# Gated graph attention plus graph convolution, residual and layer norm

A Trainium2 kernel in raw Bass, and a series of changes to it. Each change is traced through the code, then its result is given.

The kernel splits `x` and the two weight matrices into high and low float32r parts and handles 26 row tiles, each in six chunks of adjacency columns. The scalar engine computes the attention exponentials and copies adjacency blocks into `adj_r`. The vector engine masks and splits the exponentials, and the tensor engine accumulates `z1` and `z2`, turns the scaled sums and projects them. GpSimd builds the constants, the low weight parts and the normalisation moments. Before the tile loop, `w_sa_t` and `x` pass through four slots of `work`, which the two weight matrices use during tile 0, and the first 18 adjacency blocks build `z2` for tiles 0 and 1; every hand-over between engines or queues is a counted semaphore.

## The reference

~~~python
import numpy as np
import jax
import jax.numpy as jnp
def _softmax(x, axis=-1):
    return jax.nn.softmax(x, axis=axis)
def _gelu(x):
    return jax.nn.gelu(x, approximate=True)
def _silu(x):
    return jax.nn.silu(x)
def _sigmoid(x):
    return jax.nn.sigmoid(x)
def _layernorm(x, axis=-1, eps=1e-5):
    m = jnp.mean(x, axis=axis, keepdims=True)
    v = jnp.var(x, axis=axis, keepdims=True)
    return (x - m) / jnp.sqrt(v + eps)
def _scatter_add(tgt, idx, src, axis=0):
    return tgt.at[idx].add(src)
def _segment_sum(src, seg, n):
    return jax.ops.segment_sum(src, seg, n)
kernel_name = 'mk_adj_resnorm_d1_adj_512_d124f0'
def setup_inputs(seed: int = 0):
    np.random.seed(seed)
    _w = jnp.asarray
    def _rec_inputs():
        import jax
        import jax.numpy as jnp
        _gk = jax.random.key(seed)
        x = -0.0005963 + 1.001 * jax.random.normal(jax.random.fold_in(_gk, 1), (3327, 512), jnp.float32)
        _w = (1.0 + jnp.arange(3327, dtype=jnp.float32)) ** -0.5
        _w = _w / _w.mean()
        _pij = jnp.clip(0.00480914 * _w[:, None] * _w[None, :], 0.0, 1.0)
        _a = jax.random.uniform(jax.random.fold_in(_gk, 2), (3327, 3327)) < _pij
        _af = _a.astype(jnp.float32)
        adj = _af
        return x, adj
    x, adj = _rec_inputs()
    def _L0_gnn_setup():
        import jax, jax.numpy as jnp
        import numpy as np
        N = 6144
        D_IN = 512
        D_OUT = 512
        DENSITY = 0.005
        key = jax.random.key(seed)
        ks = jax.random.split(key, 12)
        x = jax.random.normal(ks[0], (N, D_IN), dtype=jnp.float32)
        adj_a = (jax.random.uniform(ks[1], (N, N)) < DENSITY).astype(jnp.float32)
        adj_b = (jax.random.uniform(ks[2], (N, N)) < DENSITY).astype(jnp.float32)
        W_sa = jax.random.normal(ks[3], (D_IN, D_OUT), dtype=jnp.float32) * (1.414 / np.sqrt(D_IN + D_OUT))
        a_sa = jax.random.normal(ks[4], (1, 2 * D_OUT), dtype=jnp.float32) * (1.414 / np.sqrt(1 + 2 * D_OUT))
        stdv = 1.0 / np.sqrt(D_OUT)
        W_gcnb = jax.random.uniform(ks[5], (D_IN, D_OUT), minval=-stdv, maxval=stdv, dtype=jnp.float32)
        b_gcnb = jax.random.uniform(ks[6], (D_OUT,), minval=-stdv, maxval=stdv, dtype=jnp.float32)
        s = 1.0 / np.sqrt(2 * D_IN)
        Wa = jax.random.uniform(ks[7], (1, 2 * D_IN), minval=-s, maxval=s, dtype=jnp.float32)
        ba = jax.random.uniform(ks[8], (1,), minval=-s, maxval=s, dtype=jnp.float32)
        Wb = jax.random.uniform(ks[9], (1, 2 * D_IN), minval=-s, maxval=s, dtype=jnp.float32)
        bb = jax.random.uniform(ks[10], (1,), minval=-s, maxval=s, dtype=jnp.float32)
        return {'x': x, 'adj_a': adj_a, 'adj_b': adj_b, 'W_sa': W_sa, 'a_sa': a_sa, 'W_gcnb': W_gcnb, 'b_gcnb': b_gcnb, 'Wa': Wa, 'ba': ba, 'Wb': Wb, 'bb': bb}
    _L0_gnn_all = _L0_gnn_setup()
    _L0_gnn_in = {k: v for k, v in _L0_gnn_all.items() if k in ('W_sa', 'a_sa', 'W_gcnb', 'b_gcnb', 'Wa', 'ba', 'Wb', 'bb', )}
    del _L0_gnn_all
    return {
        "x": x,
        "adj": adj,
        "L0_gnn_W_sa": _L0_gnn_in["W_sa"],
        "L0_gnn_a_sa": _L0_gnn_in["a_sa"],
        "L0_gnn_W_gcnb": _L0_gnn_in["W_gcnb"],
        "L0_gnn_b_gcnb": _L0_gnn_in["b_gcnb"],
        "L0_gnn_Wa": _L0_gnn_in["Wa"],
        "L0_gnn_ba": _L0_gnn_in["ba"],
        "L0_gnn_Wb": _L0_gnn_in["Wb"],
        "L0_gnn_bb": _L0_gnn_in["bb"],
    }
def reference(x, adj, L0_gnn_W_sa, L0_gnn_a_sa, L0_gnn_W_gcnb, L0_gnn_b_gcnb, L0_gnn_Wa, L0_gnn_ba, L0_gnn_Wb, L0_gnn_bb):
    import jax
    import jax.numpy as jnp
    def _L0_gnn_ref(x, adj_a, adj_b, W_sa, a_sa, W_gcnb, b_gcnb, Wa, ba, Wb, bb):
        import jax, jax.numpy as jnp
        import numpy as np
        N = 6144
        D_IN = 512
        D_OUT = 512
        DENSITY = 0.005
        type_sum_a = adj_a @ x
        type_sum_b = adj_b @ x
        attn_a = jax.nn.sigmoid(jnp.concatenate([type_sum_a, x], axis=1) @ Wa.T + ba)
        attn_b = jax.nn.sigmoid(jnp.concatenate([type_sum_b, x], axis=1) @ Wb.T + bb)
        h = x @ W_sa
        Hd = h.shape[1]
        s_left = h @ a_sa[0, :Hd]
        s_right = h @ a_sa[0, Hd:]
        scores = s_left[:, None] + s_right[None, :]
        e = jnp.where(adj_a != 0, jnp.exp(-jax.nn.leaky_relu(scores, 0.01)), 0.0)
        attn = e / (jnp.sum(e, axis=1, keepdims=True) + 1e-05)
        x_a = attn @ h
        x_b = adj_b @ (x @ W_gcnb) + b_gcnb
        return jax.nn.sigmoid(attn_a * x_a + attn_b * x_b)
    x = _layernorm(x + _L0_gnn_ref(x, adj, adj, L0_gnn_W_sa, L0_gnn_a_sa, L0_gnn_W_gcnb, L0_gnn_b_gcnb, L0_gnn_Wa, L0_gnn_ba, L0_gnn_Wb, L0_gnn_bb), axis=-1)
    return x
_drawn_inputs = setup_inputs
def setup_inputs(seed=0):
    import zlib
    import numpy as np
    out = dict(_drawn_inputs(seed))
    spreads = {}
    factors = {'L0_gnn_a_sa': 3.283, 'L0_gnn_b_gcnb': 21.63, 'L0_gnn_Wa': 3.196}
    for name, (base, spread) in spreads.items():
        noise = np.random.default_rng([zlib.crc32(name.encode()), seed]).standard_normal(out[name].shape)
        drawn = base * np.exp(spread * noise) if base else spread * noise
        out[name] = jnp.asarray(drawn.astype(out[name].dtype))
    for name, factor in factors.items():
        out[name] = (out[name] * factor).astype(out[name].dtype)
    return out
~~~

## The kernel

This version passes the check below.

~~~python
from contextlib import ExitStack
import concourse.bass as bass
from concourse import mybir
ALU = mybir.AluOpType
ACT = mybir.ActivationFunctionType
AX_X = mybir.AxisListType.X
F32 = mybir.dt.float32
F32R = mybir.dt.float32r
BF16 = mybir.dt.bfloat16
P = 128
SLOPE = 0.01
EPS_ATTN = 1e-5
EPS_NORM = 1e-5
RING = 3
E_RING = 2
STAGES = 4
def chunks_of(tiles):
    sizes = [5, 4, 4, 5, 4, 4]
    assert sum(sizes) == tiles and len(sizes) % RING == 0 and len(sizes) % E_RING == 0
    return [(sum(sizes[:c]), n) for c, n in enumerate(sizes)]
def groups_of(tiles):
    sizes = [3] * 8 + [2]
    assert sum(sizes) == tiles and 2 * len(sizes) % RING == 0
    return [(sum(sizes[:g]), n) for g, n in enumerate(sizes)]
def adj_resnorm_kernel(nc, x, adj_t, w_sa, w_sa_t, a_sa, w_gcnb, b_gcnb, wa, ba, wb, bb, out):
    TILES, _, D = x.shape
    KT = D // P
    CHUNKS = chunks_of(TILES)
    NC = len(CHUNKS)
    GROUPS = groups_of(TILES)
    EARLY = 2 * len(GROUPS)
    LAST = TILES - 1
    STAGED_X, STAGED_W = KT, KT + TILES
    assert TILES % 2 == 0
    with ExitStack() as ctx:
        def sb(name, shape, dt=F32):
            return ctx.enter_context(nc.sbuf_tensor(name, shape, dt))
        def psum(name, shape):
            return ctx.enter_context(nc.psum_tensor(name, shape, F32))
        def sem(name):
            return ctx.enter_context(nc.semaphore(name))
        x_hi = sb("x_hi", [P, TILES, D], F32R)
        x_lo = sb("x_lo", [P, TILES, D], F32R)
        w_hi = sb("w_hi", [P, 2, KT, D], F32R)
        w_lo = sb("w_lo", [P, 2, KT, D], F32R)
        width = [CHUNKS[s][1] for s in range(RING)]
        adj = [sb(f"adj{s}", [P, width[s], P]) for s in range(RING)]
        adj_r = [sb(f"adj_r{s}", [P, width[s], P], F32R) for s in range(RING)]
        e_hi = [sb(f"e_hi{s}", [P, width[s], P], F32R) for s in range(RING)]
        e_lo = [sb(f"e_lo{s}", [P, width[s], P], F32R) for s in range(RING)]
        e_raw = [sb(f"e_raw{s}", [P, max(width), P]) for s in range(E_RING)]
        esum = sb("esum", [P, 2, NC, P])
        zt_hi = sb("zt_hi", [P, 2, D], F32R)
        zt_lo = sb("zt_lo", [P, 2, D], F32R)
        work = sb("work", [P, STAGES, D])
        stage = [work[:, n, :] for n in range(STAGES)]
        zs = work[:, 0:2, :]
        y = [work[:, 2, :], work[:, 3, :]]
        x_row = sb("x_row", [P, D])
        work_a = x_row[:, :].rearrange("p (k m) -> p k m", k=KT)
        product = sb("product", [P, D], BF16)
        v_l = sb("v_l", [P, D])
        v_r = sb("v_r", [P, D])[:, :]
        w_gate = sb("w_gate", [P, 2, 2, D])
        bias_row = v_r
        ident = sb("ident", [P, P])
        ones = sb("ones", [P, P])
        diag = sb("diag", [P, P])
        l_row = sb("l_row", [P, 2, P])
        r_col = sb("r_col", [P, TILES])
        r_neg = sb("r_neg", [P, TILES])
        a_col = sb("a_col", [P, 2, KT])
        gate_bias = sb("gate_bias", [P, 2])
        row_cols = sb("row_cols", [P, 2, 3])
        held_cols = sb("held_cols", [P, 3])
        gate_z = sb("gate_z", [P, 2])
        denom = sb("denom", [P, 2, 4])
        gates = sb("gates", [P, 2, 2])
        inverse = sb("inverse", [P, 2])
        row_w = sb("row_w", [P, 2])
        alpha = sb("alpha", [P, 2])
        stats = sb("stats", [P, 2, 6])
        factor = sb("factor", [P, 8])
        scratch = sb("scratch", [P, 16])
        norm = sb("norm", [P, 2, 2])
        z1 = [psum(f"z1_{n}", [P, D]) for n in range(2)]
        z2 = [psum(f"z2_{n}", [P, D]) for n in range(2)]
        zt = [psum(f"zt_{n}", [P, D]) for n in range(2)]
        proj = psum("proj", [P, D])
        misc = psum("misc", [P, D])
        l_psum = misc[:, 0:P]
        den_psum = misc[:, P:P + 1]
        staged = [sem(f"staged{n}") for n in range(STAGES)]
        vectors = sem("vectors")
        a_loaded = sem("a_loaded")
        bias_loaded = sem("bias_loaded")
        adj_loaded = [sem(f"adj_loaded{s}") for s in range(RING)]
        stored = [sem(f"stored{n}") for n in range(2)]
        ident_zero, ident_ready = sem("ident_zero"), sem("ident_ready")
        ones_ready = sem("ones_ready")
        a_spread, v_summed, v_ready = sem("a_spread"), sem("v_summed"), sem("v_ready")
        w_hi_ready, w_lo_ready = sem("w_hi_ready"), sem("w_lo_ready")
        x_hi_ready, r_dot, r_ready, x_lo_ready = sem("x_hi_ready"), sem("r_dot"), sem("r_ready"), sem("x_lo_ready")
        bias_neg = sem("bias_neg")
        cols_held = sem("cols_held")
        row_joined, row_dots, diag_ready = sem("row_joined"), sem("row_dots"), sem("diag_ready")
        l_spread, l_ready = sem("l_spread"), sem("l_ready")
        relu_done, exp_done, adj_r_ready = sem("relu_done"), sem("exp_done"), sem("adj_r_ready")
        masked, e_hi_ready, e_lo_ready, esum_ready = sem("masked"), sem("e_hi_ready"), sem("e_lo_ready"), sem("esum_ready")
        adj_r_used, parts_used, den_ready = sem("adj_r_used"), sem("parts_used"), sem("den_ready")
        z_dots, gate_exp = sem("z_dots"), sem("gate_exp")
        gate_denoms, gates_ready = sem("gate_denoms"), sem("gates_ready")
        denoms, inverses, alpha_ready, zs_ready = sem("denoms"), sem("inverses"), sem("alpha_ready"), sem("zs_ready")
        zt_ready, zt_hi_ready, zt_lo_ready = sem("zt_ready"), sem("zt_hi_ready"), sem("zt_lo_ready")
        proj_ready, u_ready, tanh_ready = sem("proj_ready"), sem("u_ready"), sem("tanh_ready")
        y_steps, stats_ready = sem("y_steps"), sem("stats_ready")
        factor_ready, moment_steps, norm_ready, y_ready = (sem(n) for n in ("factor_ready", "moment_steps",
                                                                            "norm_ready", "y_ready"))
        block = ctx.enter_context(nc.Block())
        def since(eng, s, value):
            if not isinstance(value, int) or value > 0:
                eng.wait_ge(s, value)
        def for_tiles(eng, tile, start=0):
            for t in range(start, 2):
                tile(t, t)
            with eng.Fori(1, TILES // 2 - 1) as pair:
                tile(pair * 2, 0)
                tile(pair * 2 + 1, 1)
            tile(LAST - 1, 0)
        def piece(t, c):
            return t * NC + (EARLY + c + (NC if last(t) else 0))
        def copied(t, c):
            return t * NC + (EARLY - 2 * NC + c)
        def adj_landed(eng, base, c):
            eng.wait_ge(adj_loaded[c % RING], base + (c // RING + 1) * 16)
        def loads_before(t, again=True):
            return t * (NC // RING * 16) + (EARLY // RING + (NC // RING if last(t) and again else 0)) * 16
        def first(t):
            return isinstance(t, int) and t == 0
        def last(t):
            return isinstance(t, int) and t == LAST
        def has_older(t):
            return not isinstance(t, int) or t >= 2
        def x_rows(t):
            if isinstance(t, int):
                return x_hi[:, t, :].bitcast(F32), x_lo[:, t, :].bitcast(F32)
            return tuple(v[:, bass.ds(t, 1), :].rearrange("p o d -> p (o d)").bitcast(F32) for v in (x_hi, x_lo))
        @block.sync
        def _(sp):
            def load_stage(n):
                before = n - STAGES
                if 0 <= before < STAGED_X:
                    sp.wait_ge(v_summed, KT + before + 1)
                elif STAGED_X <= before < STAGED_W:
                    sp.wait_ge(x_lo_ready, before - STAGED_X + 1)
                elif before >= STAGED_W:
                    sp.wait_ge(w_lo_ready, before - STAGED_W + 1)
                if n < STAGED_X:
                    rows = w_sa_t[n]
                elif n < STAGED_W:
                    rows = x[n - STAGED_X]
                else:
                    rows = (w_sa, w_gcnb)[(n - STAGED_W) // KT][(n - STAGED_W) % KT]
                sp.dma_start(stage[n % STAGES], rows).then_inc(staged[n % STAGES], 16)
            def load_early(g, t):
                j, n = GROUPS[g]
                number = 2 * g + t
                since(sp, adj_r_ready, number - RING + 1)
                sp.dma_start(adj[number % RING][:, 0:n, :], adj_t[t, :, j:j + n, :]) \
                    .then_inc(adj_loaded[number % RING], 16)
            def load_adj(t, c, copies, masks):
                j, n = CHUNKS[c]
                since(sp, adj_r_ready, copies)
                since(sp, masked, masks)
                sp.dma_start(adj[c % RING][:, :, :], adj_t[t, :, j:j + n, :]).then_inc(adj_loaded[c % RING], 16)
            def store(t, parity):
                sp.wait_ge(y_ready, t + 1)
                sp.dma_start(out[t], y[parity]).then_inc(stored[parity], 16)
            sp.dma_start(a_col[:, :, :], a_sa).then_inc(a_loaded, 16)
            for n in range(KT):
                load_stage(n)
            load_early(0, 0)
            load_early(0, 1)
            for n, w in enumerate((wa, wb)):
                sp.dma_start(w_gate[:, n, :, :].rearrange("p h d -> p (h d)"),
                             w.to_broadcast([P, 2 * D])).then_inc(vectors, 16)
            for n, b in enumerate((ba, bb)):
                sp.dma_start(gate_bias[:, n:n + 1], b.to_broadcast([P, 1])).then_inc(vectors, 16)
            for g, (j, n) in enumerate(GROUPS):
                for jt in range(j, j + n):
                    load_stage(STAGED_X + jt)
                if g + 1 < len(GROUPS):
                    for t in range(2):
                        load_early(g + 1, t)
            def tile(t, parity):
                for c in range(NC):
                    if isinstance(t, int) and t < 2:
                        load_adj(t, c, EARLY, t * NC + (c - RING + 1))
                    else:
                        load_adj(t, c, 0, t * NC + (c - RING + 1))
                    if first(t):
                        for w in range(2 * KT * c // NC, 2 * KT * (c + 1) // NC):
                            load_stage(STAGED_W + w)
                if first(t):
                    sp.wait_ge(x_lo_ready, TILES)
                    sp.dma_start(bias_row, b_gcnb.to_broadcast([P, D])).then_inc(bias_loaded, 16)
                if has_older(t):
                    store(t - 2, parity)
            for_tiles(sp, tile)
            for c in range(NC):
                load_adj(LAST, c, copied(LAST, c) - (RING - 1), LAST * NC + min(c - RING + 1, 0))
            for c in range(NC):
                load_adj(LAST, c, copied(LAST, NC), LAST * NC + (c - RING + 1))
            store(LAST - 2, 1)
            store(LAST - 1, 0)
            store(LAST, 1)
            for n in range(2):
                sp.wait_ge(stored[n], 16 * TILES // 2)
        @block.gpsimd
        def _(pool):
            nc.gpsimd.memset(ident[:, :], 0.0).then_inc(ident_zero, 1)
            pool.wait_ge(ident_zero, 1)
            nc.gpsimd.affine_select(out=ident[:, :], in_=ident[:, :], compare_op=ALU.not_equal, fill=1.0, base=0,
                                    pattern=[[-1, P]], channel_multiplier=1).then_inc(ident_ready, 1)
            nc.gpsimd.memset(ones[:, :], 1.0).then_inc(ones_ready, 1)
            for n, value in enumerate((0.5, 1.0 / D, 0.25, EPS_NORM, -0.5, 1.5, 1.0)):
                nc.gpsimd.memset(factor[:, n:n + 1], value).then_inc(factor_ready, 1)
            pool.wait_ge(factor_ready, 7)
            def split_w(k, m):
                n = STAGED_W + m * KT + k
                pool.wait_ge(staged[n % STAGES], 16 * (n // STAGES + 1))
                pool.wait_ge(w_hi_ready, m * KT + k + 1)
                nc.gpsimd.tensor_tensor(w_lo[:, m, k, :], stage[n % STAGES], w_hi[:, m, k, :].bitcast(F32),
                                        ALU.subtract).then_inc(w_lo_ready, 1)
            for m in range(2):
                for k in range(KT):
                    split_w(k, m)
            def moments(t, parity):
                s, m = stats[:, parity, :], scratch
                pool.wait_ge(stats_ready, t + 1)
                steps = [
                    (m[:, 0:2], s[:, 1:3], s[:, 4:6], ALU.add),
                    (m[:, 2:3], s[:, 1:2], s[:, 4:5], ALU.subtract),
                    (m[:, 3:4], m[:, 2:3], m[:, 2:3], ALU.mult),
                    (m[:, 4:6], m[:, 0:2], factor[:, 0:2], ALU.mult),
                    (m[:, 6:7], m[:, 3:4], factor[:, 2:3], ALU.mult),
                    (m[:, 7:8], m[:, 5:6], m[:, 6:7], ALU.add),
                    (m[:, 8:9], m[:, 7:8], factor[:, 3:4], ALU.add),
                    (m[:, 9:10], m[:, 8:9], factor[:, 4:5], ALU.pow),
                    (m[:, 10:11], m[:, 9:10], m[:, 9:10], ALU.mult),
                    (m[:, 11:12], m[:, 10:11], m[:, 8:9], ALU.mult),
                    (m[:, 12:13], m[:, 11:12], factor[:, 4:5], ALU.mult),
                    (m[:, 13:14], m[:, 12:13], factor[:, 5:6], ALU.add),
                    (norm[:, parity, 1:2], m[:, 13:14], m[:, 9:10], ALU.mult),
                    (norm[:, parity, 0:1], m[:, 4:5], factor[:, 6:7], ALU.mult),
                ]
                for n, (dst, a, b, op) in enumerate(steps):
                    if n:
                        pool.wait_ge(moment_steps, t * (len(steps) - 1) + n)
                    ins = nc.gpsimd.tensor_tensor(dst, a, b, op)
                    ins.then_inc(moment_steps if n < len(steps) - 1 else norm_ready, 1)
            for_tiles(pool, moments)
            moments(LAST, 1)
        @block.scalar
        def _(act):
            def w_part(k, m):
                n = STAGED_W + m * KT + k
                act.wait_ge(staged[n % STAGES], 16 * (n // STAGES + 1))
                nc.scalar.copy(w_hi[:, m, k, :], stage[n % STAGES]).then_inc(w_hi_ready, 1)
            def x_part(jt):
                n = STAGED_X + jt
                act.wait_ge(staged[n % STAGES], 16 * (n // STAGES + 1))
                nc.scalar.copy(x_hi[:, jt, :], stage[n % STAGES]).then_inc(x_hi_ready, 1)
            def weights(t, parity, c):
                j, n = CHUNKS[c]
                e = e_raw[c % E_RING]
                if c == 0:
                    act.wait_ge(l_ready, t + 1)
                if first(t):
                    act.wait_ge(r_ready, j + n)
                since(act, esum_ready, t * NC + (c - E_RING + 1))
                for k in range(n):
                    ins = nc.scalar.activation(e[:, k, :], l_row[:, parity, :], ACT.Relu,
                                                bias=r_col[:, j + k:j + k + 1])
                ins.then_inc(relu_done, 1)
                act.wait_ge(relu_done, t * NC + (c + 1))
                for k in range(n):
                    ins = nc.scalar.activation(e[:, k, :], e[:, k, :], ACT.Exp, scale=SLOPE - 1.0,
                                                bias=r_neg[:, j + k:j + k + 1])
                ins.then_inc(exp_done, 1)
            def adjacency(t, c):
                adj_landed(act, loads_before(t, again=False), c)
                act.wait_ge(adj_r_used, copied(t, c) - (RING - 1))
                nc.scalar.copy(adj_r[c % RING][:, :, :], adj[c % RING][:, :, :]).then_inc(adj_r_ready, 1)
            def adjacency_early(g, t):
                n, number = GROUPS[g][1], 2 * g + t
                act.wait_ge(adj_loaded[number % RING], (number // RING + 1) * 16)
                since(act, adj_r_used, number - RING + 1)
                nc.scalar.copy(adj_r[number % RING][:, 0:n, :], adj[number % RING][:, 0:n, :]) \
                    .then_inc(adj_r_ready, 1)
            def gate_exps(t, parity):
                act.wait_ge(z_dots, t * 2 + 2)
                act.wait_ge(cols_held, t + 1)
                for g in range(2):
                    nc.scalar.activation(denom[:, parity, g:g + 1], gate_z[:, g:g + 1], ACT.Exp, scale=-1.0,
                                         bias=held_cols[:, g:g + 1])
                nc.scalar.activation(row_w[:, parity:parity + 1], held_cols[:, 2:3], ACT.Exp,
                                     scale=-SLOPE).then_inc(gate_exp, 1)
            def zt_part(t, h):
                act.wait_ge(zt_ready, t * 2 + (2 - h))
                since(act, proj_ready, t * 2 - h)
                nc.scalar.copy(zt_hi[:, h, :], zt[h][:, :]).then_inc(zt_hi_ready, 1)
            def tanh_half(t, parity):
                act.wait_ge(u_ready, t + 1)
                nc.scalar.activation(y[parity], y[parity], ACT.Tanh, scale=0.5).then_inc(tanh_ready, 1)
            act.wait_ge(v_summed, KT)
            nc.scalar.copy(v_r, zt[1][:, :]).then_inc(v_ready, 1)
            for g, (j, n) in enumerate(GROUPS):
                for jt in range(j, j + n):
                    x_part(jt)
                for t in range(2):
                    adjacency_early(g, t)
                if g == 1:
                    act.wait_ge(v_summed, 2 * KT)
                    nc.scalar.copy(v_l[:, :], zt[0][:, :]).then_inc(v_ready, 1)
                if g == 7:
                    weights(0, 0, 0)
                    weights(0, 0, 1)
            def tile(t, parity):
                for c in range(NC):
                    if not (first(t) and c < 2):
                        weights(t, parity, c)
                    if has_older(t):
                        adjacency(t, c)
                    if first(t):
                        for w in range(2 * KT * c // NC, 2 * KT * (c + 1) // NC):
                            w_part(w % KT, w // KT)
                    if c == 3 and not first(t):
                        gate_exps(t - 1, 1 - parity)
                        if has_older(t):
                            tanh_half(t - 2, parity)
                    if c == 5 and not first(t):
                        zt_part(t - 1, 1)
                        zt_part(t - 1, 0)
            for_tiles(act, tile)
            for c in range(NC):
                adjacency(LAST, c)
                if c < 2:
                    weights(LAST, 1, c)
                if c == 2:
                    gate_exps(LAST - 1, 0)
                    tanh_half(LAST - 2, 1)
            zt_part(LAST - 1, 1)
            zt_part(LAST - 1, 0)
            weights(LAST, 1, 2)
            weights(LAST, 1, 3)
            gate_exps(LAST, 1)
            weights(LAST, 1, 4)
            tanh_half(LAST - 1, 0)
            weights(LAST, 1, 5)
            zt_part(LAST, 1)
            zt_part(LAST, 0)
            tanh_half(LAST, 1)
        @block.tensor
        def _(pe):
            def sum_v(h):
                for k in range(KT):
                    pe.wait_ge(a_spread, (1 - h) * KT + k + 1)
                    pe.wait_ge(staged[k], 16)
                    nc.tensor.matmul(zt[h][:, :], work_a[:, k, :], stage[k], start=(k == 0),
                                     stop=(k == KT - 1)).then_inc(v_summed, 1)
            def spread_l(t):
                pe.wait_ge(diag_ready, t + 1)
                nc.tensor.matmul(l_psum, ones[:, :], diag[:, :], start=True, stop=True).then_inc(l_spread, 1)
            def sum_z2(buffer, parity, j, n):
                for k in range(n):
                    jt = j + k
                    nc.tensor.matmul(z2[parity][:, :], buffer[:, k, :], x_hi[:, jt, :], start=(jt == 0), stop=False)
                    ins = nc.tensor.matmul(z2[parity][:, :], buffer[:, k, :], x_lo[:, jt, :], start=False,
                                           stop=(jt == TILES - 1))
                ins.then_inc(adj_r_used, 1)
            def early(g, t):
                j, n = GROUPS[g]
                number = 2 * g + t
                pe.wait_ge(adj_r_ready, number + 1)
                pe.wait_ge(x_lo_ready, j + n)
                sum_z2(adj_r[number % RING], t, j, n)
            def chunk_z2(t, parity, c):
                pe.wait_ge(adj_r_ready, copied(t, c) + 1)
                if c == 0:
                    pe.wait_ge(zs_ready, t * 2 - 2)
                sum_z2(adj_r[c % RING], parity, *CHUNKS[c])
            def chunk_z1(t, parity, c):
                j, n = CHUNKS[c]
                s = c % RING
                pe.wait_ge(e_lo_ready, t * NC + (c + 1))
                for k in range(n):
                    jt = j + k
                    nc.tensor.matmul(z1[parity][:, :], e_hi[s][:, k, :], x_hi[:, jt, :], start=(jt == 0), stop=False)
                    nc.tensor.matmul(z1[parity][:, :], e_hi[s][:, k, :], x_lo[:, jt, :], start=False, stop=False)
                    ins = nc.tensor.matmul(z1[parity][:, :], e_lo[s][:, k, :], x_hi[:, jt, :], start=False,
                                           stop=(jt == TILES - 1))
                ins.then_inc(parts_used, 1)
            def denominator(t, parity):
                pe.wait_ge(esum_ready, t * NC + NC)
                pe.wait_ge(l_ready, TILES if last(t) else t + 2)
                since(pe, denoms, t)
                for c in range(NC):
                    ins = nc.tensor.matmul(den_psum, esum[:, parity, c, :], ones[:, 0:1], start=(c == 0),
                                            stop=(c == NC - 1))
                ins.then_inc(den_ready, 1)
            def turn(t, h):
                pe.wait_ge(zs_ready, t * 2 + (2 - h))
                since(pe, zt_lo_ready, t * 2 - h)
                for k in range(KT):
                    ins = nc.tensor.transpose(zt[h][:, k * P:(k + 1) * P], zs[:, h, k * P:(k + 1) * P], ident[:, :])
                ins.then_inc(zt_ready, 1)
            def project(t, h):
                pe.wait_ge(zt_lo_ready, t * 2 + (2 - h))
                if h == 1:
                    if first(t):
                        pe.wait_ge(w_lo_ready, 2 * KT)
                    since(pe, u_ready, t)
                for k in range(KT):
                    for a, b in ((zt_hi, w_hi), (zt_hi, w_lo), (zt_lo, w_hi)):
                        ins = nc.tensor.matmul(proj[:, :], a[:, h, k * P:(k + 1) * P], b[:, h, k, :],
                                               start=(h == 1 and k == 0 and a is zt_hi and b is w_hi),
                                               stop=(h == 0 and k == KT - 1 and a is zt_lo))
                ins.then_inc(proj_ready, 1)
            sum_v(1)
            sum_v(0)
            for g in range(len(GROUPS)):
                for t in range(2):
                    early(g, t)
                if g == 6:
                    spread_l(0)
            def tile(t, parity):
                for c in range(NC):
                    if has_older(t):
                        chunk_z2(t, parity, c)
                    chunk_z1(t, parity, c)
                    if c == 0:
                        since(pe, denoms, t - 1)
                        spread_l(t + 1)
                    if c == 2 and not first(t):
                        turn(t - 1, 1)
                        turn(t - 1, 0)
                    if c == 4 and not first(t):
                        project(t - 1, 1)
                        project(t - 1, 0)
                denominator(t, parity)
            for_tiles(pe, tile)
            for c in range(NC):
                chunk_z2(LAST, 1, c)
                if c == 2:
                    turn(LAST - 1, 1)
                    turn(LAST - 1, 0)
            chunk_z1(LAST, 1, 0)
            project(LAST - 1, 1)
            project(LAST - 1, 0)
            for c in range(1, NC):
                chunk_z1(LAST, 1, c)
                if c == 4:
                    turn(LAST, 1)
            denominator(LAST, 1)
            project(LAST, 1)
            turn(LAST, 0)
            project(LAST, 0)
        @block.vector
        def _(dve):
            def dot(in0, in1, scale, start, accum, done, count):
                since(dve, done, count)
                nc.vector.tensor_tensor_reduce(product[:, :], in0, in1, scale, start, ALU.mult, ALU.add,
                                               accum).then_inc(done, 1)
            dve.wait_ge(a_loaded, 16)
            dve.wait_ge(ones_ready, 1)
            for h in (1, 0):
                if h == 0:
                    dve.wait_ge(v_summed, KT)
                for k in range(KT):
                    nc.vector.tensor_scalar(work_a[:, k, :], ones[:, :], a_col[:, h, k:k + 1], None, ALU.mult) \
                        .then_inc(a_spread, 1)
            dve.wait_ge(vectors, 16 * 4)
            nc.vector.tensor_scalar(gate_bias[:, :], gate_bias[:, :], -1.0, None, ALU.mult).then_inc(bias_neg, 1)
            dve.wait_ge(bias_neg, 1)
            dve.wait_ge(v_ready, 1)
            def sources(g):
                j, n = GROUPS[g]
                for jt in range(j, j + n):
                    item = STAGED_X + jt
                    dve.wait_ge(staged[item % STAGES], 16 * (item // STAGES + 1))
                    dot(stage[item % STAGES], v_r, 1.0, 0.0, r_col[:, jt:jt + 1], r_dot, jt)
                    dve.wait_ge(x_hi_ready, jt + 1)
                    nc.vector.tensor_tensor(x_lo[:, jt, :], stage[item % STAGES], x_hi[:, jt, :].bitcast(F32),
                                            ALU.subtract).then_inc(x_lo_ready, 1)
                dve.wait_ge(r_dot, j + n)
                nc.vector.tensor_scalar(r_neg[:, j:j + n], r_col[:, j:j + n], -SLOPE, None, ALU.mult) \
                    .then_inc(r_ready, n)
            def target(t, parity):
                hi, lo = x_rows(t)
                nc.vector.tensor_tensor(x_row[:, :], hi, lo, ALU.add).then_inc(row_joined, 1)
                dve.wait_ge(row_joined, t + 1)
                dot(x_row[:, :], v_l[:, :], 1.0, 0.0, row_cols[:, parity, 2:3], row_dots, t * 3)
                for g in range(2):
                    dot(x_row[:, :], w_gate[:, g, 1, :], -1.0, gate_bias[:, g:g + 1], row_cols[:, parity, g:g + 1],
                        row_dots, t * 3 + (g + 1))
                since(dve, l_spread, t)
                dve.wait_ge(row_dots, t * 3 + 3)
                nc.vector.tensor_scalar(diag[:, :], ident[:, :], row_cols[:, parity, 2:3], None, ALU.mult) \
                    .then_inc(diag_ready, 1)
            def hold_cols(t, parity):
                nc.vector.tensor_copy(held_cols[:, :], row_cols[:, parity, :]).then_inc(cols_held, 1)
            def l_copy(t, parity):
                dve.wait_ge(l_spread, t + 1)
                nc.vector.tensor_copy(l_row[:, parity, :], l_psum).then_inc(l_ready, 1)
            def parts(t, parity, c):
                n = CHUNKS[c][1]
                s = c % RING
                e = e_raw[c % E_RING][:, 0:n, :]
                count = t * NC + (c + 1)
                dve.wait_ge(exp_done, count)
                adj_landed(dve, loads_before(t), c)
                if has_older(t) and not last(t):
                    dve.wait_ge(adj_r_ready, copied(t, c) + 1)
                nc.vector.scalar_tensor_tensor(e, adj[s][:, :, :], 0.0, e, ALU.not_equal, ALU.mult) \
                    .then_inc(masked, 1)
                dve.wait_ge(masked, count)
                since(dve, parts_used, t * NC + (c - RING + 1))
                nc.vector.tensor_copy(e_hi[s][:, :, :], e).then_inc(e_hi_ready, 1)
                dve.wait_ge(e_hi_ready, count)
                nc.vector.tensor_tensor(e_lo[s][:, :, :], e, e_hi[s][:, :, :].bitcast(F32), ALU.subtract) \
                    .then_inc(e_lo_ready, 1)
                if c == 0:
                    since(dve, den_ready, t - 1)
                nc.vector.tensor_reduce(esum[:, parity, c, :], e.rearrange("p j i -> p i j"), AX_X, ALU.add) \
                    .then_inc(esum_ready, 1)
            def gate_dots(t, parity):
                if last(t):
                    dve.wait_ge(adj_r_used, copied(LAST, NC))
                else:
                    dve.wait_ge(parts_used, t * NC + NC)
                for g in range(2):
                    dot(z2[parity][:, :], w_gate[:, g, 0, :], 1.0, 0.0, gate_z[:, g:g + 1], z_dots, t * 2 + g)
            def scale_z2(t, parity):
                dve.wait_ge(gate_exp, t + 1)
                nc.vector.tensor_scalar(denom[:, parity, 0:2], denom[:, parity, 0:2], 1.0, None, ALU.add) \
                    .then_inc(gate_denoms, 1)
                dve.wait_ge(gate_denoms, t + 1)
                nc.vector.reciprocal(gates[:, parity, :], denom[:, parity, 0:2]).then_inc(gates_ready, 1)
                dve.wait_ge(gates_ready, t + 1)
                if first(t):
                    dve.wait_ge(w_lo_ready, 2 * KT)
                    dve.wait_ge(bias_loaded, 16)
                since(dve, zt_ready, t * 2)
                nc.vector.tensor_scalar(zs[:, 1, :], z2[parity][:, :], gates[:, parity, 1:2], None, ALU.mult) \
                    .then_inc(zs_ready, 1)
            def scale_z1(t, parity):
                dve.wait_ge(den_ready, t + 1)
                nc.vector.tensor_scalar(denom[:, parity, 2:3], den_psum, row_w[:, parity:parity + 1], EPS_ATTN,
                                        ALU.mult, ALU.add).then_inc(denoms, 1)
                dve.wait_ge(denoms, t + 1)
                nc.vector.reciprocal(inverse[:, parity:parity + 1], denom[:, parity, 2:3]).then_inc(inverses, 1)
                dve.wait_ge(inverses, t + 1)
                nc.vector.scalar_tensor_tensor(alpha[:, parity:parity + 1], gates[:, parity, 0:1],
                                               row_w[:, parity:parity + 1], inverse[:, parity:parity + 1], ALU.mult,
                                               ALU.mult).then_inc(alpha_ready, 1)
                dve.wait_ge(alpha_ready, t + 1)
                nc.vector.tensor_scalar(zs[:, 0, :], z1[parity][:, :], alpha[:, parity:parity + 1], None, ALU.mult) \
                    .then_inc(zs_ready, 1)
            def zt_rest(t, h):
                dve.wait_ge(zt_hi_ready, t * 2 + (2 - h))
                since(dve, proj_ready, t * 2 - h)
                nc.vector.tensor_tensor(zt_lo[:, h, :], zt[h][:, :], zt_hi[:, h, :].bitcast(F32),
                                        ALU.subtract).then_inc(zt_lo_ready, 1)
            def add_bias(t, parity):
                dve.wait_ge(proj_ready, t * 2 + 2)
                if has_older(t):
                    dve.wait_ge(stored[parity], (t - parity) * 8)
                nc.vector.scalar_tensor_tensor(y[parity], bias_row, gates[:, parity, 1:2], proj[:, :],
                                               ALU.mult, ALU.add).then_inc(u_ready, 1)
            def residual(t, parity):
                hi, lo = x_rows(t)
                dve.wait_ge(tanh_ready, t + 1)
                nc.vector.scalar_tensor_tensor(y[parity], y[parity], 0.5, lo, ALU.mult, ALU.add).then_inc(y_steps, 1)
                dve.wait_ge(y_steps, t * 2 + 1)
                nc.vector.scalar_tensor_tensor(y[parity], y[parity], 0.5, hi, ALU.add, ALU.add).then_inc(y_steps, 1)
                dve.wait_ge(y_steps, t * 2 + 2)
                nc.vector.bn_stats(stats[:, parity, :], y[parity]).then_inc(stats_ready, 1)
            def normalise(t, parity):
                dve.wait_ge(norm_ready, t + 1)
                nc.vector.tensor_scalar(y[parity], y[parity], norm[:, parity, 0:1], norm[:, parity, 1:2],
                                        ALU.subtract, ALU.mult).then_inc(y_ready, 1)
            for g in range(len(GROUPS)):
                sources(g)
                if g == 2:
                    dve.wait_ge(v_ready, 2)
                    dve.wait_ge(x_lo_ready, GROUPS[0][1])
                    target(0, 0)
                if g == 7:
                    l_copy(0, 0)
            def tile(t, parity):
                for c in range(NC):
                    parts(t, parity, c)
                    if c == 0:
                        if not first(t):
                            hold_cols(t - 1, 1 - parity)
                            dve.wait_ge(cols_held, t)
                        target(t + 1, 1 - parity)
                    if c == 2:
                        if has_older(t):
                            add_bias(t - 2, parity)
                        if not first(t):
                            gate_dots(t - 1, 1 - parity)
                    if c == 3:
                        l_copy(t + 1, 1 - parity)
                        if not first(t):
                            scale_z2(t - 1, 1 - parity)
                            scale_z1(t - 1, 1 - parity)
                    if c == 4 and has_older(t):
                        residual(t - 2, parity)
                    if c == 5:
                        if not first(t):
                            zt_rest(t - 1, 1)
                            zt_rest(t - 1, 0)
                        if has_older(t):
                            normalise(t - 2, parity)
            for_tiles(dve, tile)
            add_bias(LAST - 2, 1)
            hold_cols(LAST - 1, 0)
            gate_dots(LAST - 1, 0)
            scale_z2(LAST - 1, 0)
            scale_z1(LAST - 1, 0)
            dve.wait_ge(gate_exp, LAST)
            hold_cols(LAST, 1)
            residual(LAST - 2, 1)
            zt_rest(LAST - 1, 1)
            zt_rest(LAST - 1, 0)
            for c in range(3):
                parts(LAST, 1, c)
            normalise(LAST - 2, 1)
            parts(LAST, 1, 3)
            gate_dots(LAST, 1)
            parts(LAST, 1, 4)
            scale_z2(LAST, 1)
            add_bias(LAST - 1, 0)
            parts(LAST, 1, 5)
            residual(LAST - 1, 0)
            zt_rest(LAST, 1)
            normalise(LAST - 1, 0)
            scale_z1(LAST, 1)
            zt_rest(LAST, 0)
            add_bias(LAST, 1)
            residual(LAST, 1)
            normalise(LAST, 1)
def kernel(x, adj, L0_gnn_W_sa, L0_gnn_a_sa, L0_gnn_W_gcnb, L0_gnn_b_gcnb, L0_gnn_Wa, L0_gnn_ba, L0_gnn_Wb,
           L0_gnn_bb):
    import numpy as np
    import concourse.bacc as bacc
    from concourse.bass_utils import run_bass_kernel_spmd
    x = np.asarray(x)
    adj = np.asarray(adj)
    nodes, d = x.shape
    tiles = -(-nodes // P)
    x_pad = np.zeros((tiles * P, d), x.dtype)
    x_pad[:nodes] = x
    adj_pad = np.zeros((tiles * P, tiles * P), adj.dtype)
    adj_pad[:nodes, :nodes] = adj
    adj_t = adj_pad.reshape(tiles, P, tiles, P).transpose(0, 3, 2, 1)
    arrays = {
        "x": x_pad.reshape(tiles, P, d),
        "adj_t": adj_t,
        "w_sa": np.asarray(L0_gnn_W_sa).reshape(d // P, P, d),
        "w_sa_t": np.asarray(L0_gnn_W_sa).T.reshape(d // P, P, d),
        "a_sa": np.asarray(L0_gnn_a_sa).reshape(2, d // P, P).transpose(2, 0, 1),
        "w_gcnb": np.asarray(L0_gnn_W_gcnb).reshape(d // P, P, d),
        "b_gcnb": np.asarray(L0_gnn_b_gcnb).reshape(1, d),
        "wa": np.asarray(L0_gnn_Wa),
        "ba": np.asarray(L0_gnn_ba).reshape(1, 1),
        "wb": np.asarray(L0_gnn_Wb),
        "bb": np.asarray(L0_gnn_bb).reshape(1, 1),
    }
    arrays = {f"{name}_dram": np.ascontiguousarray(a) for name, a in arrays.items()}
    nc = bacc.Bacc("TRN2", target_bir_lowering=False, num_devices=1)
    args = [nc.dram_tensor(name, a.shape, mybir.dt.from_np(a.dtype), kind="ExternalInput").ap()
            for name, a in arrays.items()]
    out = nc.dram_tensor("out_dram", (tiles, P, d), F32, kind="ExternalOutput").ap()
    adj_resnorm_kernel(nc, *args, out)
    r = run_bass_kernel_spmd(nc, [arrays], core_ids=[0])
    return np.asarray(r.results[0]["out_dram"]).reshape(tiles * P, d)[:nodes]
~~~

## The check

Each version is built for the chip and then run in the instruction-level simulator with its race detector on. The run must end, and the outputs must be finite and agree with the reference within bounds. A version can fail by a data race (a PSUM bank conflict among them), a semaphore race, a deadlock, NaN or inf, wrong values, a read of memory that it has not written, or a refusal by the build. The simulator fills memory that was never written with NaN and refuses most reads of bytes that still belong to an earlier tile.

## Change 1, to the kernel above

~~~diff
--- before.py
+++ after.py
@@ -57,10 +57,10 @@
         zs = work[:, 0:2, :]
         y = [work[:, 2, :], work[:, 3, :]]
         x_row = sb("x_row", [P, D])
-        work_a = x_row[:, :].rearrange("p (k m) -> p k m", k=KT)
         product = sb("product", [P, D], BF16)
         v_l = sb("v_l", [P, D])
         v_r = sb("v_r", [P, D])[:, :]
+        work_a = [v[:, :].rearrange("p (k m) -> p k m", k=KT) for v in (v_l, x_row)]
         w_gate = sb("w_gate", [P, 2, 2, D])
         bias_row = v_r
         ident = sb("ident", [P, P])
@@ -162,12 +162,6 @@
                 else:
                     rows = (w_sa, w_gcnb)[(n - STAGED_W) // KT][(n - STAGED_W) % KT]
                 sp.dma_start(stage[n % STAGES], rows).then_inc(staged[n % STAGES], 16)
-            def load_early(g, t):
-                j, n = GROUPS[g]
-                number = 2 * g + t
-                since(sp, adj_r_ready, number - RING + 1)
-                sp.dma_start(adj[number % RING][:, 0:n, :], adj_t[t, :, j:j + n, :]) \
-                    .then_inc(adj_loaded[number % RING], 16)
             def load_adj(t, c, copies, masks):
                 j, n = CHUNKS[c]
                 since(sp, adj_r_ready, copies)
@@ -179,8 +173,6 @@
             sp.dma_start(a_col[:, :, :], a_sa).then_inc(a_loaded, 16)
             for n in range(KT):
                 load_stage(n)
-            load_early(0, 0)
-            load_early(0, 1)
             for n, w in enumerate((wa, wb)):
                 sp.dma_start(w_gate[:, n, :, :].rearrange("p h d -> p (h d)"),
                              w.to_broadcast([P, 2 * D])).then_inc(vectors, 16)
@@ -189,9 +181,6 @@
             for g, (j, n) in enumerate(GROUPS):
                 for jt in range(j, j + n):
                     load_stage(STAGED_X + jt)
-                if g + 1 < len(GROUPS):
-                    for t in range(2):
-                        load_early(g + 1, t)
             def tile(t, parity):
                 for c in range(NC):
                     if isinstance(t, int) and t < 2:
@@ -292,8 +281,16 @@
                 adj_landed(act, loads_before(t, again=False), c)
                 act.wait_ge(adj_r_used, copied(t, c) - (RING - 1))
                 nc.scalar.copy(adj_r[c % RING][:, :, :], adj[c % RING][:, :, :]).then_inc(adj_r_ready, 1)
-            def adjacency_early(g, t):
-                n, number = GROUPS[g][1], 2 * g + t
+            def load_early(number):
+                g, t = number // 2, number % 2
+                j, n = GROUPS[g]
+                since(act, adj_r_ready, number - RING + 1)
+                act.dma_start(adj[number % RING][:, 0:n, :], adj_t[t, :, j:j + n, :]) \
+                    .then_inc(adj_loaded[number % RING], 16)
+            def adjacency_early(number):
+                n = GROUPS[number // 2][1]
+                if number + RING - 1 < EARLY:
+                    load_early(number + RING - 1)
                 act.wait_ge(adj_loaded[number % RING], (number // RING + 1) * 16)
                 since(act, adj_r_used, number - RING + 1)
                 nc.scalar.copy(adj_r[number % RING][:, 0:n, :], adj[number % RING][:, 0:n, :]) \
@@ -313,14 +310,19 @@
             def tanh_half(t, parity):
                 act.wait_ge(u_ready, t + 1)
                 nc.scalar.activation(y[parity], y[parity], ACT.Tanh, scale=0.5).then_inc(tanh_ready, 1)
-            act.wait_ge(v_summed, KT)
+            for number in range(RING - 1):
+                load_early(number)
+            act.wait_ge(v_summed, 2 * KT - 1)
             nc.scalar.copy(v_r, zt[1][:, :]).then_inc(v_ready, 1)
-            for g, (j, n) in enumerate(GROUPS):
-                for jt in range(j, j + n):
-                    x_part(jt)
+            for jt in range(GROUPS[0][1]):
+                x_part(jt)
+            for g in range(len(GROUPS)):
+                if g + 1 < len(GROUPS):
+                    for jt in range(GROUPS[g + 1][0], sum(GROUPS[g + 1])):
+                        x_part(jt)
                 for t in range(2):
-                    adjacency_early(g, t)
-                if g == 1:
+                    adjacency_early(2 * g + t)
+                if g == 0:
                     act.wait_ge(v_summed, 2 * KT)
                     nc.scalar.copy(v_l[:, :], zt[0][:, :]).then_inc(v_ready, 1)
                 if g == 7:
@@ -363,12 +365,13 @@
             tanh_half(LAST, 1)
         @block.tensor
         def _(pe):
-            def sum_v(h):
+            def sum_v():
+                pe.wait_ge(a_spread, 2 * KT)
                 for k in range(KT):
-                    pe.wait_ge(a_spread, (1 - h) * KT + k + 1)
                     pe.wait_ge(staged[k], 16)
-                    nc.tensor.matmul(zt[h][:, :], work_a[:, k, :], stage[k], start=(k == 0),
-                                     stop=(k == KT - 1)).then_inc(v_summed, 1)
+                    for h in (1, 0):
+                        nc.tensor.matmul(zt[h][:, :], work_a[h][:, k, :], stage[k], start=(k == 0),
+                                         stop=(k == KT - 1)).then_inc(v_summed, 1)
             def spread_l(t):
                 pe.wait_ge(diag_ready, t + 1)
                 nc.tensor.matmul(l_psum, ones[:, :], diag[:, :], start=True, stop=True).then_inc(l_spread, 1)
@@ -427,8 +430,7 @@
                                                start=(h == 1 and k == 0 and a is zt_hi and b is w_hi),
                                                stop=(h == 0 and k == KT - 1 and a is zt_lo))
                 ins.then_inc(proj_ready, 1)
-            sum_v(1)
-            sum_v(0)
+            sum_v()
             for g in range(len(GROUPS)):
                 for t in range(2):
                     early(g, t)
@@ -475,10 +477,8 @@
             dve.wait_ge(a_loaded, 16)
             dve.wait_ge(ones_ready, 1)
             for h in (1, 0):
-                if h == 0:
-                    dve.wait_ge(v_summed, KT)
                 for k in range(KT):
-                    nc.vector.tensor_scalar(work_a[:, k, :], ones[:, :], a_col[:, h, k:k + 1], None, ALU.mult) \
+                    nc.vector.tensor_scalar(work_a[h][:, k, :], ones[:, :], a_col[:, h, k:k + 1], None, ALU.mult) \
                         .then_inc(a_spread, 1)
             dve.wait_ge(vectors, 16 * 4)
             nc.vector.tensor_scalar(gate_bias[:, :], gate_bias[:, :], -1.0, None, ALU.mult).then_inc(bias_neg, 1)
~~~

The change moves the early adjacency loads to the scalar queue, issues `x_part` one group ahead, and interleaves the two sums of `sum_v`, with `work_a` laid over `v_l` and `x_row`. Two things are to be checked: whether every `v_summed` wait covers the matmuls it stands for in the new order, and whether each `load_early` on the scalar queue can proceed and finds its `adj` slot already copied.

`sum_v` issues, for each `k`, the `h = 1` matmul and then the `h = 0` one, each with `.then_inc(v_summed, 1)`. The Trainium skill's page "TensorE: Matmul & The Clock Gate" states that matmuls complete in program order, so `zt[1]` is finished at count 7 and `zt[0]` at 8. The `v_r` copy waits for `2 * KT - 1` = 7. The `v_l` copy, which overwrites `work_a[0]`, waits for 8. `stage[before]` is last read by matmul `2 * before + 2`, so 2, 4, 6, 8 are needed and `KT + before + 1` gives 5, 6, 7, 8. `target(0, 0)` writes `x_row` after `v_ready` is 2, hence after count 8.

Up to m = 15, `adjacency_early(m)` calls `load_early(m + 2)`, which waits for m on `adj_r_ready`. Copies 0 to m - 1 stand earlier in the same queue and give exactly m increments. Block m + 2 takes the slot of block m - 1, whose copy is the m-th. From `jt` = 4 on, `x_part(jt)` needs `x_lo` of `jt - 4`, and `adjacency_early(m)` needs the sums of block m - 3; the `x_hi` parts and copies behind both were issued earlier, so the queue always advances.

Verdict: it passes the check.

Result: the version passed the check.

## Change 2, on top of change 1

~~~diff
--- before.py
+++ after.py
@@ -150,7 +150,7 @@
             def load_stage(n):
                 before = n - STAGES
                 if 0 <= before < STAGED_X:
-                    sp.wait_ge(v_summed, KT + before + 1)
+                    sp.wait_ge(v_summed, 2 * (before + 1))
                 elif STAGED_X <= before < STAGED_W:
                     sp.wait_ge(x_lo_ready, before - STAGED_X + 1)
                 elif before >= STAGED_W:
@@ -162,6 +162,12 @@
                 else:
                     rows = (w_sa, w_gcnb)[(n - STAGED_W) // KT][(n - STAGED_W) % KT]
                 sp.dma_start(stage[n % STAGES], rows).then_inc(staged[n % STAGES], 16)
+            def load_early(g, t):
+                j, n = GROUPS[g]
+                number = 2 * g + t
+                since(sp, adj_r_ready, number - RING + 1)
+                sp.dma_start(adj[number % RING][:, 0:n, :], adj_t[t, :, j:j + n, :]) \
+                    .then_inc(adj_loaded[number % RING], 16)
             def load_adj(t, c, copies, masks):
                 j, n = CHUNKS[c]
                 since(sp, adj_r_ready, copies)
~~~

The change makes `load_stage` wait for `2 * (before + 1)` on `v_summed` and adds a `load_early` definition to the sync block. Two things are to be checked: whether that count covers every `sum_v` matmul that reads `stage[before]`, and whether each early adjacency block is still loaded once only, so that `adj_loaded` keeps the counts its waiters expect.

In the version it starts from, `sum_v` reads `stage[k]` with two consecutive matmuls, which raise `v_summed` to 2k + 1 and 2k + 2. The Trainium skill's page "TensorE: Matmul & The Clock Gate" states that matmuls start and complete in program order, so count 2k + 2 means that both reads of that slot are over. `load_stage` waits for `2 * (before + 1)`, which is 2, 4, 6 and 8 for the four slots. The slot is rewritten with `x[before]` only then, so `pe.wait_ge(staged[k], 16)` still finds `w_sa_t[k]` there. All eight increments come without help from items 4 and up, so the wait is met.

The sync block defines `load_early(g, t)`, and no line of that block calls it. The calls in the scalar block use the function defined there: numbers 0 and 1 at the start, then `number + RING - 1` for 2 to 17. That is 18 loads, six per slot, so each `adj_loaded` stands at 96 when the early phase ends. `loads_before(0)` is `EARLY // RING * 16` = 96, as the waiters expect.

Verdict: it passes the check.

Result: the version passed the check.

## Change 3, to the kernel above

~~~diff
--- before.py
+++ after.py
@@ -150,7 +150,7 @@
             def load_stage(n):
                 before = n - STAGES
                 if 0 <= before < STAGED_X:
-                    sp.wait_ge(v_summed, KT + before + 1)
+                    sp.wait_ge(v_summed, 2 * (before + 1))
                 elif STAGED_X <= before < STAGED_W:
                     sp.wait_ge(x_lo_ready, before - STAGED_X + 1)
                 elif before >= STAGED_W:
~~~

The change replaces the `v_summed` count that `load_stage` waits for, `KT + before + 1`, with `2 * (before + 1)`. Two things are to be checked: whether the new count covers the reads of `stage[before]` by both `sum_v(1)` and `sum_v(0)`, and whether the wait on `staged[k]` in `sum_v(0)` ensures that the slot holds `w_sa_t[k]` when the matmul reads it.

In `sum_v(1)` the matmul on `stage[k]` raises `v_summed` to k + 1, and in `sum_v(0)` the second read of that slot raises it to k + 5. `load_stage(4)` has `before = 0` and waits for 2, while the reads of `stage[0]` are increments 1 and 5. For `before` 1 and 2 the waits are 4 and 6 against 6 and 7; only `before = 3`, with 8 against 8, covers both reads. The first matmul of `sum_v(0)` also waits for five increments of `a_spread`, and the vector engine produces the fifth after `dve.wait_ge(v_summed, KT)`, so after count 4. The load of `x[0]` is released at count 2, before that matmul can be issued.

That matmul is preceded by `pe.wait_ge(staged[k], 16)`. `staged[0]` is 16 once `w_sa_t[0]` has landed and climbs to 32 with `x[0]`; a greater-or-equal wait for 16 passes throughout. Nothing orders the read of `work` by `sum_v(0)` against the write of `x[0]`. The two race, and on a chip `zt[0]` could sum rows of `x` in place of rows of `w_sa_t`.

Verdict: it fails with a data race.

Result: the version failed with a data race.

~~~text
RaceCondition: Single-core race (core 0)
READ(work) without proper synchronization with prior op WRITE(work) that updates staged0 to 32, but this READ only waited on staged0 >= 16. The prior op is SDMA packets on HWDGE queue of SP (qSPDynamicHW) engines 0,1,2,3,4,5,6,7,8,9,10,11,12,13,14,15 (#11 on engine 0).
Prior Instruction I-64 :  SP DMACopy wait:S[v_summed]>=2 out=[dt.float32@work_set:[[2048, 128], [1, 512]]] in=[dt.float32@x_dram_set:[[512, 128], [1, 512]]] queue=qSPDynamicHW mode=Copy oob_is_err=True cce_op=AluOpType.bypass single_packet=False ant_dge_precooked=True  update:S[staged0]+=16
[cut]
~~~

## Change 4, on top of change 1

~~~diff
--- before.py
+++ after.py
@@ -30,7 +30,7 @@
     GROUPS = groups_of(TILES)
     EARLY = 2 * len(GROUPS)
     LAST = TILES - 1
-    STAGED_X, STAGED_W = KT, KT + TILES
+    STAGED_W = TILES
     assert TILES % 2 == 0
     with ExitStack() as ctx:
         def sb(name, shape, dt=F32):
@@ -58,6 +58,8 @@
         y = [work[:, 2, :], work[:, 3, :]]
         x_row = sb("x_row", [P, D])
         product = sb("product", [P, D], BF16)
+        w_t = [esum[:, :, :, :].rearrange("p t c i -> p (t c i)")[:, k * D:(k + 1) * D] for k in range(3)]
+        w_t.append(e_raw[1][:, 0:KT, :].rearrange("p k i -> p (k i)"))
         v_l = sb("v_l", [P, D])
         v_r = sb("v_r", [P, D])[:, :]
         work_a = [v[:, :].rearrange("p (k m) -> p k m", k=KT) for v in (v_l, x_row)]
@@ -93,6 +95,7 @@
         staged = [sem(f"staged{n}") for n in range(STAGES)]
         vectors = sem("vectors")
         a_loaded = sem("a_loaded")
+        w_t_loaded = [sem(f"w_t_loaded{k}") for k in range(KT)]
         bias_loaded = sem("bias_loaded")
         adj_loaded = [sem(f"adj_loaded{s}") for s in range(RING)]
         stored = [sem(f"stored{n}") for n in range(2)]
@@ -149,16 +152,13 @@
         def _(sp):
             def load_stage(n):
                 before = n - STAGES
-                if 0 <= before < STAGED_X:
-                    sp.wait_ge(v_summed, KT + before + 1)
-                elif STAGED_X <= before < STAGED_W:
-                    sp.wait_ge(x_lo_ready, before - STAGED_X + 1)
+                if 0 <= before < STAGED_W:
+                    sp.wait_ge(x_lo_ready, before + 1)
+                    sp.wait_ge(r_dot, before + 1)
                 elif before >= STAGED_W:
                     sp.wait_ge(w_lo_ready, before - STAGED_W + 1)
-                if n < STAGED_X:
-                    rows = w_sa_t[n]
-                elif n < STAGED_W:
-                    rows = x[n - STAGED_X]
+                if n < STAGED_W:
+                    rows = x[n]
                 else:
                     rows = (w_sa, w_gcnb)[(n - STAGED_W) // KT][(n - STAGED_W) % KT]
                 sp.dma_start(stage[n % STAGES], rows).then_inc(staged[n % STAGES], 16)
@@ -171,16 +171,17 @@
                 sp.wait_ge(y_ready, t + 1)
                 sp.dma_start(out[t], y[parity]).then_inc(stored[parity], 16)
             sp.dma_start(a_col[:, :, :], a_sa).then_inc(a_loaded, 16)
-            for n in range(KT):
+            for k in range(KT):
+                sp.dma_start(w_t[k], w_sa_t[k]).then_inc(w_t_loaded[k], 16)
+            for n in range(STAGES):
                 load_stage(n)
             for n, w in enumerate((wa, wb)):
                 sp.dma_start(w_gate[:, n, :, :].rearrange("p h d -> p (h d)"),
                              w.to_broadcast([P, 2 * D])).then_inc(vectors, 16)
             for n, b in enumerate((ba, bb)):
                 sp.dma_start(gate_bias[:, n:n + 1], b.to_broadcast([P, 1])).then_inc(vectors, 16)
-            for g, (j, n) in enumerate(GROUPS):
-                for jt in range(j, j + n):
-                    load_stage(STAGED_X + jt)
+            for n in range(STAGES, TILES):
+                load_stage(n)
             def tile(t, parity):
                 for c in range(NC):
                     if isinstance(t, int) and t < 2:
@@ -257,7 +258,7 @@
                 act.wait_ge(staged[n % STAGES], 16 * (n // STAGES + 1))
                 nc.scalar.copy(w_hi[:, m, k, :], stage[n % STAGES]).then_inc(w_hi_ready, 1)
             def x_part(jt):
-                n = STAGED_X + jt
+                n = jt
                 act.wait_ge(staged[n % STAGES], 16 * (n // STAGES + 1))
                 nc.scalar.copy(x_hi[:, jt, :], stage[n % STAGES]).then_inc(x_hi_ready, 1)
             def weights(t, parity, c):
@@ -312,10 +313,10 @@
                 nc.scalar.activation(y[parity], y[parity], ACT.Tanh, scale=0.5).then_inc(tanh_ready, 1)
             for number in range(RING - 1):
                 load_early(number)
-            act.wait_ge(v_summed, 2 * KT - 1)
-            nc.scalar.copy(v_r, zt[1][:, :]).then_inc(v_ready, 1)
             for jt in range(GROUPS[0][1]):
                 x_part(jt)
+            act.wait_ge(v_summed, KT)
+            nc.scalar.copy(v_r, zt[1][:, :]).then_inc(v_ready, 1)
             for g in range(len(GROUPS)):
                 if g + 1 < len(GROUPS):
                     for jt in range(GROUPS[g + 1][0], sum(GROUPS[g + 1])):
@@ -366,11 +367,11 @@
         @block.tensor
         def _(pe):
             def sum_v():
-                pe.wait_ge(a_spread, 2 * KT)
-                for k in range(KT):
-                    pe.wait_ge(staged[k], 16)
-                    for h in (1, 0):
-                        nc.tensor.matmul(zt[h][:, :], work_a[h][:, k, :], stage[k], start=(k == 0),
+                for h in (1, 0):
+                    for k in range(KT):
+                        pe.wait_ge(a_spread, (1 - h) * KT + k + 1)
+                        pe.wait_ge(w_t_loaded[k], 16)
+                        nc.tensor.matmul(zt[h][:, :], work_a[h][:, k, :], w_t[k], start=(k == 0),
                                          stop=(k == KT - 1)).then_inc(v_summed, 1)
             def spread_l(t):
                 pe.wait_ge(diag_ready, t + 1)
@@ -483,16 +484,20 @@
             dve.wait_ge(vectors, 16 * 4)
             nc.vector.tensor_scalar(gate_bias[:, :], gate_bias[:, :], -1.0, None, ALU.mult).then_inc(bias_neg, 1)
             dve.wait_ge(bias_neg, 1)
-            dve.wait_ge(v_ready, 1)
             def sources(g):
                 j, n = GROUPS[g]
                 for jt in range(j, j + n):
-                    item = STAGED_X + jt
+                    item = jt
                     dve.wait_ge(staged[item % STAGES], 16 * (item // STAGES + 1))
-                    dot(stage[item % STAGES], v_r, 1.0, 0.0, r_col[:, jt:jt + 1], r_dot, jt)
+                    if g > 0:
+                        dot(stage[item % STAGES], v_r, 1.0, 0.0, r_col[:, jt:jt + 1], r_dot, jt)
                     dve.wait_ge(x_hi_ready, jt + 1)
                     nc.vector.tensor_tensor(x_lo[:, jt, :], stage[item % STAGES], x_hi[:, jt, :].bitcast(F32),
                                             ALU.subtract).then_inc(x_lo_ready, 1)
+                if g == 0:
+                    dve.wait_ge(v_ready, 1)
+                    for jt in range(j, j + n):
+                        dot(stage[jt % STAGES], v_r, 1.0, 0.0, r_col[:, jt:jt + 1], r_dot, jt)
                 dve.wait_ge(r_dot, j + n)
                 nc.vector.tensor_scalar(r_neg[:, j:j + n], r_col[:, j:j + n], -SLOPE, None, ALU.mult) \
                     .then_inc(r_ready, n)
~~~

The change loads `w_sa_t` into `w_t`, laid over `esum` and `e_raw[1]`, stages `x` from the start, and puts the first group's `r_col` dots after its `x_lo` subtractions. Two things are to be checked: whether `sum_v` has finished with `w_t` before `weights` and `parts` write there, and whether the `x_lo_ready` and `r_dot` waits protect each slot's readers without a cycle through `v_ready`.

`esum` holds 2 * 6 * 128 = 1536 columns per partition, three rows of 512, and `e_raw[1][:, 0:KT, :]` holds the fourth. `sum_v` raises `v_summed` to 8 with its last read of `w_t`. The scalar engine waits for `2 * KT` at `g == 0`, ahead of `weights(0, 0, 1)` at `g == 7`, its first write to `e_raw[1]`. The vector engine waits for `v_ready` of 2, which follows that count, before any `parts` writes `esum`. Both writers come after the last read.

A slot holding `x[jt]` is read by `x_part`, by the dot and by the subtraction. `load_stage` waits for `before + 1` on both `x_lo_ready` and `r_dot`; the subtraction itself waits for `x_hi_ready`, so all three readers are covered.

`v_ready` 1 needs `v_summed` 4, which needs only `a_spread` and `w_t_loaded`, plus `x_part(0)` to `x_part(2)` on items loaded without a wait. The vector engine's first three subtractions need `x_part(0)` to `x_part(2)` and loads issued without a wait, and not `v_ready`. Its first dots then follow `v_ready` 1 and release items 4 to 6. No circle forms.

Verdict: it passes the check.

Result: the version passed the check.

## Change 5, to the kernel above

~~~diff
--- before.py
+++ after.py
@@ -268,7 +268,7 @@
                 act.wait_ge(staged[n % STAGES], 16 * (n // STAGES + 1))
                 nc.scalar.copy(w_hi[:, m, k, :], stage[n % STAGES]).then_inc(w_hi_ready, 1)
             def x_part(jt):
-                n = STAGED_X + jt
+                n = jt
                 act.wait_ge(staged[n % STAGES], 16 * (n // STAGES + 1))
                 nc.scalar.copy(x_hi[:, jt, :], stage[n % STAGES]).then_inc(x_hi_ready, 1)
             def weights(t, parity, c):
~~~

The change makes `x_part` compute its staging item as `jt` in place of `STAGED_X + jt`. Two things are to be checked: whether the `staged` count that `x_part` waits for covers the load that puts `x[jt]` into the slot, and whether `x_hi` and the `x_lo` that `sources` subtracts from it come from the same contents of that slot.

`x[jt]` is staging item `STAGED_X + jt` = `jt + 4`, which uses the same slot as item `jt`, one load later. For `jt = 0` the load of `x[0]` takes `staged[0]` to 32, while `x_part(0)` now waits for `16 * (0 // 4 + 1)` = 16, which the load of `w_sa_t[0]` supplies. The scalar engine reaches this copy after `act.wait_ge(v_summed, KT)` and the `v_r` copy. `load_stage(4)` rewrites `stage[0]` after `v_summed` reaches `KT + before + 1` = 5. That fifth increment comes from `sum_v(0)`, which waits for `a_spread` and `staged`; neither depends on the scalar engine. So the DMA writing `work` and the scalar copy reading it are unordered, which is a data race.

The second place is also broken. `sources` waits for 32 on `staged[0]` and subtracts `x_hi` from `x[0]`, while `x_part(0)` may have copied `w_sa_t[0]`, so the two parts may belong to different contents. That mismatch shows only in later values; the unordered write is met at the first `x` load.

Verdict: it fails with a data race.

Result: the version failed with a data race.

~~~text
RaceCondition: Single-core race (core 0)
WRITE(work) without proper synchronization with prior op READ(work) which is Activation instruction #2, but this WRITE is only synchronized with Activation instructions through #0. The current op is SDMA packets on HWDGE queue of SP (qSPDynamicHW) engines 0,1,2,3,4,5,6,7,8,9,10,11,12,13,14,15 (#11 on engine 0).
Prior Instruction I-660 : ACT TensorCopy wait:S[staged0]>=16 out=[dt.float32r@x_hi_set:[[13312, 128], [1, 512]]] in=[dt.float32@work_set:[[2048, 128], [1, 512]]]  update:S[x_hi_ready]++1
Current Instruction I-64 :  SP DMACopy wait:S[v_summed]>=5 out=[dt.float32@work_set:[[2048, 128], [1, 512]]] in=[dt.float32@x_dram_set:[[512, 128], [1, 512]]] queue=qSPDynamicHW mode=Copy oob_is_err=True cce_op=AluOpType.bypass single_packet=False ant_dge_precooked=True  update:S[staged0]+=16
~~~

## Change 6, to the kernel above

~~~diff
--- before.py
+++ after.py
@@ -292,8 +292,16 @@
                 adj_landed(act, loads_before(t, again=False), c)
                 act.wait_ge(adj_r_used, copied(t, c) - (RING - 1))
                 nc.scalar.copy(adj_r[c % RING][:, :, :], adj[c % RING][:, :, :]).then_inc(adj_r_ready, 1)
-            def adjacency_early(g, t):
-                n, number = GROUPS[g][1], 2 * g + t
+            def load_early(number):
+                g, t = number // 2, number % 2
+                j, n = GROUPS[g]
+                since(act, adj_r_ready, number - RING + 1)
+                act.dma_start(adj[number % RING][:, 0:n, :], adj_t[t, :, j:j + n, :]) \
+                    .then_inc(adj_loaded[number % RING], 16)
+            def adjacency_early(number):
+                n = GROUPS[number // 2][1]
+                if number + RING - 1 < EARLY:
+                    load_early(number + RING - 1)
                 act.wait_ge(adj_loaded[number % RING], (number // RING + 1) * 16)
                 since(act, adj_r_used, number - RING + 1)
                 nc.scalar.copy(adj_r[number % RING][:, 0:n, :], adj[number % RING][:, 0:n, :]) \
@@ -313,14 +321,19 @@
             def tanh_half(t, parity):
                 act.wait_ge(u_ready, t + 1)
                 nc.scalar.activation(y[parity], y[parity], ACT.Tanh, scale=0.5).then_inc(tanh_ready, 1)
+            for number in range(RING - 1):
+                load_early(number)
+            for jt in range(GROUPS[0][1]):
+                x_part(jt)
             act.wait_ge(v_summed, KT)
             nc.scalar.copy(v_r, zt[1][:, :]).then_inc(v_ready, 1)
-            for g, (j, n) in enumerate(GROUPS):
-                for jt in range(j, j + n):
-                    x_part(jt)
+            for g in range(len(GROUPS)):
+                if g + 1 < len(GROUPS):
+                    for jt in range(GROUPS[g + 1][0], sum(GROUPS[g + 1])):
+                        x_part(jt)
                 for t in range(2):
-                    adjacency_early(g, t)
-                if g == 1:
+                    adjacency_early(2 * g + t)
+                if g == 0:
                     act.wait_ge(v_summed, 2 * KT)
                     nc.scalar.copy(v_l[:, :], zt[0][:, :]).then_inc(v_ready, 1)
                 if g == 7:
~~~

The change adds early adjacency loads on the scalar queue, issues `x_part` one group ahead, with the first group's before the `v_r` copy, and moves the `v_l` copy earlier. Two things are to be checked: whether each early block is loaded once only across the sync and scalar queues, so that `adj_loaded` counts hold, and whether the reordered `x_part` waits can be met before the `v_r` and `v_l` copies.

The sync block calls `load_early(0, 0)`, `load_early(0, 1)` and then `load_early(g + 1, t)` for each group, 18 loads in all. The scalar block now calls its own `load_early` for numbers 0 to 17, with the same `adj[number % RING][:, 0:n, :]` and the same semaphore. For number 0 both pass -2 to `since`, which emits no wait. The sync queue reaches its load after `a_col` and four unblocked stage loads; the scalar queue begins with its own. The Trainium skill's page "DMA: Bandwidth & Descriptors" states that the ordering available between DMAs is a wait on the completion semaphore. None stands between these two writes of `adj[0]`, so they race. The counts break too: block 0 alone brings `adj_loaded[0]` to 32, the value that `adjacency_early(3)` takes as proof that block 3 landed.

The reordered `x_part(0)` to `x_part(2)` need items 4 to 6, whose loads wait for `v_summed` 5, 6 and 7. Those increments do not depend on the scalar queue, so that place holds. `x_part(3)` does not: its item 7 follows the sync queue's `load_early(1, 1)`, which waits for one `adj_r_ready`, and that first copy now stands behind `x_part(3)`. The two queues would block each other; the doubled load of `adj[0]` is met before that.

Verdict: it fails with a data race.

Result: the version failed with a data race.

~~~text
RaceCondition: Single-core race (core 0)
WRITE(adj0) without proper synchronization with prior op WRITE(adj0) that updates adj_loaded0 to 16, but this WRITE only waited on adj_loaded0 >= 0. Both are SDMA packets (numbered per (queue, engine) ring, over the whole run, in the order their producers registered them): prior is packets on HWDGE queue of Activation (qActDynamicHW) engines 0,1,2,3,4,5,6,7,8,9,10,11,12,13,14,15 (#0 on engine 0); current is packets on HWDGE queue of SP (qSPDynamicHW) engines 0,1,2,3,4,5,6,7,8,9,10,11,12,13,14,15 (#5 on engine 0): different DMA queues, and nothing but a waited semaphore orders packets across qu [cut]
[cut]
~~~
